# A change to a kernel

A Trainium2 kernel in raw Bass for eight cores. Each change is traced through the code before it is run; then its result is given, and at the end why.

## The inputs

From the reference program:

~~~python
kernel_name = 'mk_seq_preln_d1_jaxref_1024_888129'
def setup_inputs(seed: int = 0):
    np.random.seed(seed)
    _w = jnp.asarray
    def _L0_attn_setup():
        import jax, jax.numpy as jnp
        import numpy as np
        B, N, DIM = (2, 4096, 1024)
        H, DH, F = (16, 64, 256)
        key = jax.random.key(seed)
        ks = jax.random.split(key, 12)
        s = 1.0 / np.sqrt(DIM)
        inp = {'x': jax.random.normal(ks[0], (B, N, DIM), jnp.float32), 'Wq': jax.random.normal(ks[1], (DIM, H * DH), jnp.float32) * s, 'bq': jax.random.normal(ks[2], (H * DH,), jnp.float32) * 0.02, 'Wk': jax.random.normal(ks[3], (DIM, H * DH), jnp.float32) * s, 'bk': jax.random.normal(ks[4], (H * DH,), jnp.float32) * 0.02, 'Wv': jax.random.normal(ks[5], (DIM, H * DH), jnp.float32) * s, 'bv': jax.random.normal(ks[6], (H * DH,), jnp.float32) * 0.02, 'Wproj': jax.random.normal(ks[7], (H * DH, DIM), jnp.float32) * s, 'bproj': jax.random.normal(ks[8], (DIM,), jnp.float32) * 0.02, 'wq_feat': jax.random.normal(ks[9], (DH, F), jnp.float32) / np.sqrt(DH), 'wk_feat': jax.random.normal(ks[10], (DH, F), jnp.float32) / np.sqrt(DH)}
        return inp
    _L0_attn_in = _L0_attn_setup()
    def _L0_ffn_setup():
        import jax, jax.numpy as jnp
        import numpy as np
        D_MODEL = 1024
        D_FF = 4096
        NUM_EXPERTS = 8
        B, N = (16, 1024)
        key = jax.random.key(seed)
        ks = jax.random.split(key, 7)
        s_in = 1.0 / np.sqrt(D_MODEL)
        s_ff = 1.0 / np.sqrt(D_FF)
        return {'x': jax.random.normal(ks[0], (B, N, D_MODEL), dtype=jnp.float32), 'Wr': jax.random.uniform(ks[1], (D_MODEL, NUM_EXPERTS), jnp.float32, -s_in, s_in), 'br': jax.random.uniform(ks[2], (NUM_EXPERTS,), jnp.float32, -s_in, s_in), 'W1': jax.random.uniform(ks[3], (NUM_EXPERTS, D_MODEL, D_FF), jnp.float32, -s_in, s_in), 'b1': jax.random.uniform(ks[4], (NUM_EXPERTS, D_FF), jnp.float32, -s_in, s_in), 'W2': jax.random.uniform(ks[5], (NUM_EXPERTS, D_FF, D_MODEL), jnp.float32, -s_ff, s_ff), 'b2': jax.random.uniform(ks[6], (NUM_EXPERTS, D_MODEL), jnp.float32, -s_ff, s_ff)}
    _L0_ffn_in = _L0_ffn_setup()
    _d = {
        "L0_attn_x": _L0_attn_in["x"],
        "L0_attn_Wq": _L0_attn_in["Wq"],
        "L0_attn_bq": _L0_attn_in["bq"],
        "L0_attn_Wk": _L0_attn_in["Wk"],
        "L0_attn_bk": _L0_attn_in["bk"],
        "L0_attn_Wv": _L0_attn_in["Wv"],
        "L0_attn_bv": _L0_attn_in["bv"],
        "L0_attn_Wproj": _L0_attn_in["Wproj"],
        "L0_attn_bproj": _L0_attn_in["bproj"],
        "L0_attn_wq_feat": _L0_attn_in["wq_feat"],
        "L0_attn_wk_feat": _L0_attn_in["wk_feat"],
        "L0_ffn_Wr": _L0_ffn_in["Wr"],
        "L0_ffn_br": _L0_ffn_in["br"],
        "L0_ffn_W1": _L0_ffn_in["W1"],
        "L0_ffn_b1": _L0_ffn_in["b1"],
        "L0_ffn_W2": _L0_ffn_in["W2"],
        "L0_ffn_b2": _L0_ffn_in["b2"],
    }
    _x0 = _d["L0_attn_x"]
    _d["L0_attn_x"] = jax.random.normal(jax.random.fold_in(jax.random.key(seed), 1), (8, 8192, 1024), dtype=_x0.dtype)
    del _x0
    return _d
~~~

## The kernel

This version passes the check below. Parts that the changes do not touch are left out, as marked.

~~~python
import contextlib
import numpy as np
# ... lines 3 to 9 stand in the diff
I32 = mybir.dt.int32
AF = mybir.ActivationFunctionType
ALU = mybir.AluOpType
AXX = mybir.AxisListType.X
N_CORES = 8
SEQ = 8192
D = 1024
H = 16
FD = 256
DFF = 4096
NEXP = 8
TG = 512
NG = SEQ // TG
NSUB = SEQ // 128
NU = 8 * NG
TC = 256
NCT = SEQ // TC
# ... lines 27 to 29 left out
RING = 11
NSLOT = NU + LAG_P + 4
KB = 1024
SMALL0 = 16512
# ... lines 34 to 41 stand in the diff
F1_POS = {tf: i for i, tf in enumerate(F1_ORDER)}
F1_DONE = [max(F1_POS[(t, fc)] for fc in range(32)) + 1 for t in range(NCT)]
def build_program():
    nc = bass.Bass("TRN2", target_bir_lowering=False)
    x_d = nc.dram_tensor("x", [SEQ, D], F32, kind="ExternalInput")
    wq_d = nc.dram_tensor("wq", [D, D], F32, kind="ExternalInput")
# ... lines 48 to 63 stand in the diff
    eyef_d = nc.dram_tensor("eyef", [128, 128], F32, kind="ExternalInput")
    out_d = nc.dram_tensor("out", [SEQ, D], F32, kind="ExternalOutput")
    x1_scr = nc.dram_tensor("x1scr", [SEQ, D], F32, kind="Internal")
    xn_scr = nc.dram_tensor("xnscr", [NG, 128, 8, TG], BF16, kind="Internal")
    y_scr = nc.dram_tensor("yscr", [SEQ, D], BF16, kind="Internal")
    ds_scr = nc.dram_tensor("dsscr", [NG, H, TG], F32, kind="Internal")
    di_scr = nc.dram_tensor("discr", [NG, H, TG], F32, kind="Internal")
# ... lines 71 to 74 left out
    def small(name, shape, dt):
        n = 4 * int(np.prod(shape[1:]))
        t = at(name, shape, dt, small_at[0])
        small_at[0] += (n + 31) // 32 * 32
        assert small_at[0] <= MAIN0
        return t
    def main(name, shape, dt, kb):
        return at(name, shape, dt, MAIN0 + int(kb * KB))
    def sem(name):
        return ctx.enter_context(nc.semaphore(name))
    epscol = small("epscol", [128, 1], F32)
    eyef = small("eyef_s", [128, 128], F32)
# ... lines 87 to 105 stand in the diff
    rstd = small("rstd", [128, 4], F32)
    bsty = small("bsty", [128, 48], F32)
    mvy = small("mvy", [128, 8], F32)
    lnvy = small("lnvy", [128, 4], F32)
    rstdy = small("rstdy", [128, 4], F32)
    wk = main("wk_s", [128, 8, D], BF16, 0)
    wv = main("wv_s", [128, 8, D], BF16, 16)
    wq = main("wq_s", [128, 8, D], BF16, 32)
    wp = main("wp_s", [128, 8, D], BF16, 48)
    xnT = [main(f"xnT{i}", [128, 8, TG], BF16, 64 + 8 * i) for i in range(2)]
    kT = main("kT", [128, 8, TG], BF16, 80)
    v = [main(f"v{i}", [128, 4, H, 65], BF16, 88 + 8.125 * i) for i in range(2)]
    kp = [main(f"kp{i}", [128, 2, 1024], BF16, 104.25 + 4 * i) for i in range(2)]
    ctxacc = main("ctxacc", [65, H * FD], F32, 112.25)
    xa = [main(f"xa{i}", [128, D], F32, 128.25 + 4 * i) for i in range(8)]
    xn = [main(f"xn{i}", [128, 4, D], BF16, 160.25 + 8 * i) for i in range(2)]
    bvrep = main("bvrep_s", [128, D], F32, 176.25)
    dinvb = main("dinvb", [128, 8, TG], F32, 0)
    attT = [main(f"attT{i}", [128, 8, TG], BF16, 16 + 8 * i) for i in range(2)]
    qT = main("qT", [128, 8, TG], BF16, 80)
    xb = [main(f"xb{i}", [128, D], F32, 88 + 4 * i) for i in range(8)]
    wr = main("wr_s", [128, 512], F32, 120)
    qp = [main(f"qp{i}", [128, 2048], BF16, 128.25 + 4 * i) for i in range(RING)]
    y = [main(f"y{i}", [128, D], BF16, 172.25 + 2 * i) for i in range(8)]
    b0 = 188.25
    eye = main("eye", [128, 128], BF16, b0)
    wqf = main("wqf_s", [128, FD], BF16, b0 + 0.25)
    wkf = main("wkf_s", [128, FD], BF16, b0 + 0.75)
    ctxT = main("ctxT", [128, 32, 64], BF16, b0 + 1.25)
    ks = main("ks", [128, 32, 32], BF16, b0 + 5.25)
    bprep = main("bprep_s", [128, D], F32, b0 + 7.25)
# ... lines 137 to 160 stand in the diff
    s_wk = [sem(f"s_wk{i}") for i in range(2)]
    s_wv = [sem(f"s_wv{i}") for i in range(2)]
    s_wq = sem("s_wq")
    s_wp = sem("s_wp")
    s_ms = sem("s_memset")
    s_d = sem("s_dve_chain")
    s_xa = [sem(f"s_xa{i}") for i in range(8)]
    s_va = sem("s_va")
    s_ln = sem("s_ln")
    s_rstd = sem("s_rstd")
# ... lines 171 to 176 stand in the diff
    s_vmm = sem("s_vmm")
    s_vev = sem("s_vev")
    s_kf = sem("s_kf")
    s_kexp = sem("s_kexp")
# ... lines 181 to 187 left out
    s_qf = sem("s_qf")
# ... lines 189 to 209 left out
    s_rdve = sem("s_router_dve")
    s_rpe = sem("s_router_pe")
    s_idx = sem("s_idx")
    s_gb1 = sem("s_gb1")
    s_gb2 = sem("s_gb2")
    s_gw1 = [sem(f"s_gw1_{i}") for i in range(5)]
    s_gw2 = [sem(f"s_gw2_{i}") for i in range(4)]
    s_ytc = [sem(f"s_ytc{i}") for i in range(3)]
    s_x1c = [sem(f"s_x1c{i}") for i in range(3)]
    s_f1 = sem("s_f1")
    s_hev = sem("s_hev")
# ... lines 221 to 227 stand in the diff
                sp.wait_ge(s_aff, n - 7)
            sp.dma_start(out=xa[n % 8][:, :], in_=x_d[n * 128:(n + 1) * 128, :]
                         ).then_inc(s_xa[n % 8], 16)
        def load_xn(g):
            sp.wait_ge(s_xst[g % 2], 16 * (NG // 2))
            if g < 2:
                sp.wait_ge(s_vmm, 8 * (NG - 1 + g))
            else:
                sp.wait_ge(s_qmm, 8 * (g - 1))
            sp.dma_start(out=xnT[g % 2][:, :, :], in_=xn_scr[g]).then_inc(s_xnl[g % 2], 16)
# ... lines 238 to 258 stand in the diff
        for u in range(NSLOT + 1):
            if u % 4 == 1 and 0 <= (u - 5) // 4 < 2 * NG:
                hf = (u - 5) // 4
                g, r0 = hf // 2, 2 * (hf % 2)
# ... lines 263 to 269 left out
            if u % 4 == 3 and 0 <= (u - 7) // 4 < 2 * NG:
# ... lines 271 to 276 left out
                if hf == 0:
                    sp.wait_ge(s_kmm, NU)
                if hf >= 2:
                    sp.wait_ge(s_att, 4 * (hf - 1))
                for par in range(2):
                    sp.dma_start(out=dinvb[64 * par:64 * par + 64, h0 // 2:h0 // 2 + 4, :],
                                 in_=di_scr[g, h0 + par:h0 + 8:2, :].partition_broadcast(64)
                                 ).then_inc(s_dbc[hf % 2], 16)
            if u % 8 == 1 and 2 <= (u + 15) // 8 < NG:
# ... lines 286 to 304 left out
                sp.dma_start(out=y_scr[n * 128:(n + 1) * 128, :], in_=y[n % 8][:, :]
                             ).then_inc(s_yst[n % 8], 16)
            if u == 3:
                sp.wait_ge(s_cfin, 8)
# ... lines 309 to 314 stand in the diff
                    load_x1(sp, n)
        for t in range(NCT):
            if t + 3 < NCT:
                sp.wait_ge(s_f1, F1_DONE[t])
                load_yt(sp, t + 3)
            for n in (2 * t, 2 * t + 1):
                sp.wait_ge(s_oc, 2 * n + 2)
                sp.dma_start(out=out_d[n * 128:(n + 1) * 128, :], in_=x1c[n % 3][:, :]
# ... lines 323 to 328 left out
    def load_yt(sp, t):
        for n in (2 * t, 2 * t + 1):
            sp.wait_ge(s_yst[n % 8], 16 * (n // 8 + 1))
        sp.dma_start_transpose(out=ytc[t % 3][:, :, :], in_=y_scr[t * TC:(t + 1) * TC, :]
                               ).then_inc(s_ytc[t % 3], 16)
    def load_x1(sp, n):
        sp.wait_ge(s_x1st[n % 8], 16 * (n // 8 + 1))
        sp.dma_start(out=x1c[n % 3][:, :], in_=x1_scr[n * 128:(n + 1) * 128, :]
                     ).then_inc(s_x1c[n % 3], 16)
    def act_prog(act):
        n_ln = [0]
        def rstd_of(s_var, n_var, var, ln, out, s_out):
            act.wait_ge(s_var, n_var)
            act.activation(ln, var, AF.Ln, bias=epscol[:, :], scale=1.0).then_inc(s_ln, 1)
# ... lines 343 to 354 stand in the diff
                           ).then_inc(s_kev, 1)
        def k_exp(g, p):
            n = 8 * g + p
            for par in range(2):
# ... lines 359 to 361 left out
                act.activation(kp[p % 2][:, par, :], PF[par][:, :], AF.Exp).then_inc(s_kexp, 1)
        def q_ev(n):
            act.wait_ge(s_qmm, n + 1)
            act.activation(qT[:, n % 8, :], PK[:, :], AF.Identity,
                           bias=bqc[:, n % 8:n % 8 + 1], scale=1.0).then_inc(s_qev, 1)
        def q_exp(u, fc):
            act.wait_ge(s_qf, 2 * u + fc + 1)
            if fc == 0 and u >= RING:
                act.wait_ge(s_n, u - RING + 1)
# ... lines 371 to 384 stand in the diff
                elif p >= 1:
                    if p == 1:
                        act.wait_ge(s_const, 16 * N_CONST)
                    q_ev(p - 1)
                if p == 4 and g + 3 < NG:
                    rstd_a(g + 3)
        for u in range(NSLOT + 1):
            if u < NU:
                q_exp(u, 0)
            if u + LAG_Q < NU:
                q_ev(u + LAG_Q)
            if u < NU:
                q_exp(u, 1)
# ... lines 398 to 404 stand in the diff
                           scale=1.0).then_inc(s_hev, 1)
    def dve_prog(dve):
        n_d = [0]
        def mark(ins):
            n_d[0] += 1
            ins.then_inc(s_d, 1)
            return n_d[0]
        def stats_a(g, s):
            n = 4 * g + s
            dve.wait_ge(s_xa[n % 8], 16 * (n // 8 + 1))
            b = 12 * s
            dve.bn_stats(bst[:, b:b + 6], xa[n % 8][:, 0:512])
            c = mark(dve.bn_stats(bst[:, b + 6:b + 12], xa[n % 8][:, 512:1024]))
            dve.wait_ge(s_d, c)
            dve.bn_aggr(mv[:, 2 * s:2 * s + 2],
                        bst[:, b:b + 12].rearrange("p (a b) -> p a b", b=6)
# ... lines 421 to 440 stand in the diff
            if g == 0:
                dve.tensor_copy(dst, PC[0:65, :]).then_inc(s_cev, 1)
            else:
# ... lines 444 to 450 stand in the diff
                              bvrep[:, half * 512:half * 512 + 512]
                              .rearrange("p (a b) -> p a b", b=64), ALU.add).then_inc(s_vev, 1)
        def c_fin(p):
            pv = PT[:, 0:260].rearrange("p (a b) -> p a b", b=65)
# ... lines 455 to 457 left out
        def att(n):
# ... lines 459 to 464 left out
            dve.tensor_tensor(attT[g % 2][:, p, :], PV[:, :], dinvb[:, p, :], ALU.mult
                              ).then_inc(s_att, 1)
        def d_add(hf):
# ... lines 468 to 470 left out
            dve.tensor_scalar(dsb[:, :], PD, 1e-6, None, ALU.add).then_inc(s_dadd, 1)
# ... lines 472 to 476 left out
        def x1_ev(w):
            n, half = w // 2, w % 2
            dve.wait_ge(s_pr, w + 1)
            if half == 0:
                dve.wait_ge(s_xbp, n + 1)
            dst = xb[n % 8][:, half * 512:half * 512 + 512]
            dve.tensor_tensor(dst, PR[w % 2], dst, ALU.add).then_inc(s_x1, 1)
        def stats_y(w):
            n, half = w // 2, w % 2
# ... lines 486 to 488 left out
            c = mark(dve.bn_stats(bsty[:, b + 6 * half:b + 6 * half + 6],
                                  xb[n % 8][:, half * 512:half * 512 + 512]))
            if half == 1:
                dve.wait_ge(s_d, c)
                dve.bn_aggr(mvy[:, 2 * s:2 * s + 2],
                            bsty[:, b:b + 12].rearrange("p (a b) -> p a b", b=6)
                            ).then_inc(s_vy, 1)
        def apply_y(n):
# ... lines 497 to 501 left out
            dve.tensor_scalar(y[n % 8][:, :], xb[n % 8][:, :], mvy[:, 2 * s:2 * s + 1],
                              rstdy[:, s:s + 1], ALU.subtract, ALU.mult).then_inc(s_yaff, 1)
        dve.memset(epscol[:, :], 1e-5).then_inc(s_ms, 1)
        for i in range(2):
            dve.memset(v[i][:, :, :, 64:65], 1.0).then_inc(s_ms, 1)
# ... lines 507 to 546 stand in the diff
                    c_fin(p - 2)
        for u in range(NSLOT + 1):
            if u == 0:
                c_acc(NG - 1, 7)
# ... lines 551 to 553 left out
            if 0 <= u - LAG_P - 1 < NU:
# ... lines 555 to 558 left out
            if u % 4 == 3 and 0 <= (u - 7) // 4 < 2 * NG:
                d_rec((u - 7) // 4)
            if 0 <= u - LAG_N < NU:
                att(u - LAG_N)
            if u % 4 == 0 and 0 <= (u - 4) // 4 < 2 * NG:
                d_add((u - 4) // 4)
            if 0 <= u - LAG_P < NU:
# ... lines 566 to 568 left out
        c = mark(dve.scalar_tensor_tensor(dsb[:, :], PT[:, :], 1.0, wr[:, :], ALU.mult,
                                          ALU.mult, accum_out=part[:, :]))
        dve.wait_ge(s_d, c)
        dve.tensor_scalar(rsum[:, :], rc[:, 16:24], part[:, :], None, ALU.mult
                          ).then_inc(s_rdve, 1)
        dve.wait_ge(s_rpe, 1)
        c = mark(dve.scalar_tensor_tensor(score[:, :], PK[:, 0:8], 1.0 / SEQ, rc[:, 0:8],
                                          ALU.mult, ALU.add))
        dve.wait_ge(s_d, c)
        c = mark(dve.reduce_max(smax[:, :], score[:, :], axis=AXX))
        dve.wait_ge(s_d, c)
        c = mark(dve.tensor_scalar(cand[:, :], score[:, :], smax[:, :], -8.0, ALU.is_ge,
                                   ALU.mult))
# ... lines 582 to 593 stand in the diff
            dve.wait_ge(s_x1c[n % 3], 16 * (n // 3 + 1))
            c = mark(dve.tensor_tensor(xt[:, :], xt[:, :], b2rep[:, :], ALU.add))
            dve.wait_ge(s_d, c)
            for half in range(2):
                dve.wait_ge(s_f2, 2 * n + half + 1)
                dst = xt[:, half * 512:half * 512 + 512]
                dve.tensor_tensor(dst, P2[2 * (n % 2) + half], dst, ALU.add).then_inc(s_oc, 1)
    def pe_prog(pe):
        def t_a(g, p):
# ... lines 603 to 618 stand in the diff
                pe.wait_ge(s_wk[p // 4], 16)
            for dc in range(8):
                i_k = pe.matmul(PK[:, :], wk[:, dc, p * 128:(p + 1) * 128],
# ... lines 622 to 630 stand in the diff
                i_v = pe.matmul(PV[:, :], xnT[g % 2][:, dc, s * 128:(s + 1) * 128],
                                wv[:, dc, half * 512:half * 512 + 512],
                                start=(dc == 0), stop=(dc == 7))
            i_v.then_inc(s_vmm, 1)
        def k_feat(g, p):
# ... lines 636 to 639 left out
            for s in range(4):
                for par in range(2):
                    i_f = pe.matmul(PF[par][:, s * 256:(s + 1) * 256],
                                    kT[64 * par:64 * par + 64, p, s * 128:(s + 1) * 128],
                                    wkf[64 * par:64 * par + 64, :], start=True, stop=True)
                    if s == 3:
                        i_f.then_inc(s_kf, 1)
        def k_ctx(g, p):
# ... lines 648 to 653 left out
            for par in range(2):
                for s in range(4):
                    i_c = pe.matmul(PC[0:65, par * 256:(par + 1) * 256],
                                    v[g % 2][:, s, 2 * p + par, :],
                                    kp[p % 2][:, par, s * 256:(s + 1) * 256],
                                    start=(s == 0), stop=(s == 3))
# ... lines 660 to 668 stand in the diff
                i_t = pe.transpose(PT[:, i * 65:(i + 1) * 65], ctxacc[:, c0:c0 + 128],
                                   eyef[0:65, 0:65])
            i_t.then_inc(s_ctf, 1)
        def q_proj(n):
# ... lines 673 to 675 left out
            if n == 0:
                pe.wait_ge(s_wq, 16)
                pe.wait_ge(s_kev, NU)
            else:
                pe.wait_ge(s_qev, n)
            for dc in range(8):
                i_q = pe.matmul(PK[:, :], wq[:, dc, p * 128:(p + 1) * 128],
                                xnT[g % 2][:, dc, :], start=(dc == 0), stop=(dc == 7))
            i_q.then_inc(s_qmm, 1)
        def q_feat(u, fc):
            if fc == 0:
                pe.wait_ge(s_qev, u + 1)
            if u == 0 and fc == 0:
                pe.wait_ge(s_kexp, 2 * NU)
            else:
                pe.wait_ge(s_qexp, 2 * u + fc)
            for par in range(2):
                i_f = pe.matmul(PF[0][:, par * 512:(par + 1) * 512],
                                wqf[64 * par:64 * par + 64, fc * 128:(fc + 1) * 128],
                                qT[64 * par:64 * par + 64, u % 8, :], start=True, stop=True)
            i_f.then_inc(s_qf, 1)
        def num(n):
            p = n % 8
            if n == 0:
                pe.wait_ge(s_cfin, 8)
                pe.wait_ge(s_vev, NU)
# ... lines 702 to 704 left out
            for fc in range(2):
                for par in range(2):
                    c0 = fc * 1024 + par * 512
                    i_n = pe.matmul(PV[64 * par:64 * par + 64, :],
                                    ctxT[:, 4 * p + 2 * par + fc, :],
                                    qp[n % RING][:, c0:c0 + 512], start=(fc == 0),
                                    stop=(fc == 1))
            i_n.then_inc(s_n, 1)
        def den(i):
# ... lines 714 to 719 left out
            for fc in range(2):
                for j in range(4):
                    pair, par = 2 * i + j // 2, j % 2
                    c0 = fc * 1024 + par * 512
                    i_d = pe.matmul(PD[32 * j:32 * j + 32, :],
                                    ks[:, 4 * (pair % 8) + 2 * par + fc, :],
                                    qp[pair % RING][:, c0:c0 + 512],
                                    start=(k == 0 and fc == 0), stop=(k == 1 and fc == 1))
            i_d.then_inc(s_dmm, 1)
        def proj(w):
            g, s, half = w // 8, (w % 8) // 2, w % 2
# ... lines 731 to 736 left out
            for dc in range(8):
                i_p = pe.matmul(PR[w % 2], attT[g % 2][:, dc, s * 128:(s + 1) * 128],
                                wp[:, dc, half * 512:half * 512 + 512],
                                start=(dc == 0), stop=(dc == 7))
            i_p.then_inc(s_pr, 1)
        def y_sum(j):
# ... lines 743 to 745 left out
            for half in range(2):
                for k in range(2):
                    r0 = 32 * (half + 2 * k)
                    i_s = pe.matmul(PT[r0:r0 + 32, :], ones32[:, :],
                                    y[(2 * j + k) % 8][:, half * 512:half * 512 + 512],
                                    start=(j == 0), stop=(j == NSUB // 2 - 1))
            i_s.then_inc(s_ysm, 1)
        pe.wait_ge(s_eye, 16)
        for p in range(8):
# ... lines 755 to 763 stand in the diff
            for p in range(8):
                k_feat(g, p)
                if g + 1 < NG:
                    k_proj(g + 1, p)
                elif p >= 1:
                    q_proj(p - 1)
                if p > 0:
                    k_ctx(g, p - 1)
                elif g > 0:
# ... lines 773 to 780 stand in the diff
                    ctx_t(p - 2)
        pe.wait_ge(s_wqf, 16)
        for u in range(NSLOT):
            if u < NU:
                q_feat(u, 0)
            if u == 0:
                k_ctx(NG - 1, 7)
# ... lines 788 to 790 left out
            if u + LAG_Q < NU:
                q_proj(u + LAG_Q)
            if u < NU:
                q_feat(u, 1)
            if 0 <= u - LAG_N < NU:
                num(u - LAG_N)
            if u % 2 == 0 and 2 <= u < NU + 2:
                den((u - 2) // 2)
            if 0 <= u - LAG_P < NU:
                proj(u - LAG_P)
            w = u - LAG_P - 7
            if w >= 0 and w % 4 == 0 and w // 4 < NSUB // 2:
                y_sum(w // 4)
# ... lines 804 to 817 stand in the diff
            st, half = k // 2, k % 2
            for fc in range(fc0, fc1):
                i_f = pe.matmul(P2[k], hb[t % 3][:, fc, st * 128:(st + 1) * 128],
                                w2[fc][:, half * 512:half * 512 + 512],
                                start=(fc == 0), stop=(fc == 31))
# ... lines 823 to 829 stand in the diff
                for fc in range(c0 // 128, (c0 + cw) // 128):
                    f1(t, fc)
# ... lines 832 to 842 stand in the diff
                    f2(t, k, 0, 32)
            if t + 3 < NCT:
                pe.wait_ge(s_ytc[t % 3], 16 * ((t + 3) // 3 + 1))
# ... lines 846 to 863 stand in the diff
        for n in range(NSUB):
            pool.wait_ge(s_xb[n % 8], 16 * (n // 8 + 1))
# ... lines 866 to 895 stand in the diff
        block.vector(dve_prog)
        block.tensor(pe_prog)
        block.gpsimd(pool_prog)
# ... lines 899 to 905 left out
def _stage_inputs(L0_attn_x, L0_attn_Wq, L0_attn_bq, L0_attn_Wk, L0_attn_bk, L0_attn_Wv,
                  L0_attn_bv, L0_attn_Wproj, L0_attn_bproj, L0_attn_wq_feat,
                  L0_attn_wk_feat, L0_ffn_Wr, L0_ffn_br, L0_ffn_W1, L0_ffn_b1,
                  L0_ffn_W2, L0_ffn_b2):
    f32 = np.float32
    def c(a):
        return np.ascontiguousarray(np.asarray(a, dtype=f32))
    def rows(a):
        return np.ascontiguousarray(np.broadcast_to(c(a).reshape(1, -1), (128, a.size)))
    x = c(L0_attn_x)
    wqf = np.ascontiguousarray(np.concatenate([c(L0_attn_wq_feat)] * 2, axis=0))
    wkf = np.ascontiguousarray(np.concatenate([c(L0_attn_wk_feat)] * 2, axis=0))
    eyebf = np.eye(128, dtype=np.float32).astype(ml_dtypes.bfloat16)
    eyef = np.eye(128, dtype=f32)
    wrt = c(L0_ffn_Wr).T
    wr = np.zeros((4, 32, 512), dtype=f32)
# ... lines 922 to 942 stand in the diff
    }
    in_maps = []
    for core in range(N_CORES):
        m = dict(common)
        m["x"] = np.ascontiguousarray(x[core])
        in_maps.append(m)
    return in_maps
def kernel(**inputs):
# ... lines 951 to 953 left out
    out = np.stack([np.asarray(r["out"], dtype=np.float32) for r in res.results], axis=0)
    return out
~~~

## The check

Each version is built for the chip and then run in the instruction-level simulator with its race detector on. The run must end, and the outputs must be finite and agree with the reference within bounds. A version can fail by a data race, a semaphore race, a deadlock, NaN or inf, wrong values, a read of memory that it has not written, or a refusal by the build. The simulator fills memory that was never written with NaN and refuses most reads of bytes that still belong to an earlier tile.

## Change 1, to the kernel above

~~~diff
--- before.py
+++ after.py
@@ -3,7 +3,6 @@
 import ml_dtypes
 import concourse.bass as bass
 import concourse.mybir as mybir
-from concourse.bass import IndirectOffsetOnAxis
 from concourse.bass_utils import run_bass_kernel_spmd
 F32 = mybir.dt.float32
 BF16 = mybir.dt.bfloat16
@@ -34,8 +33,7 @@
 MAIN0 = 20352
 MAIN_END = MAIN0 + 204 * KB
 W1_BLOCKS = [(0, 512), (512, 512), (1024, 1024), (2048, 1024), (3072, 1024)]
-W1_OFF = [0, 8, 16, 24, 48, 56, 76, 84]
-W2_OFF = [92 + 2 * i for i in range(18)] + [176 + 2 * i for i in range(14)]
+W2_BLOCKS = [(0, 8), (8, 18), (18, 25), (25, 32)]
 F1_ORDER = [(t, fc) for c0, cw in W1_BLOCKS for t in range(3)
             for fc in range(c0 // 128, (c0 + cw) // 128)]
 F1_ORDER += [(t, fc) for t in range(3, NCT) for fc in range(32)]
@@ -48,16 +46,15 @@
     wk_d = nc.dram_tensor("wk", [D, D], F32, kind="ExternalInput")
     wv_d = nc.dram_tensor("wv", [D, D], F32, kind="ExternalInput")
     wp_d = nc.dram_tensor("wp", [D, D], F32, kind="ExternalInput")
-    bq_d = nc.dram_tensor("bq", [D], F32, kind="ExternalInput")
-    bk_d = nc.dram_tensor("bk", [D], F32, kind="ExternalInput")
+    bc_d = nc.dram_tensor("bcols", [128, 16], F32, kind="ExternalInput")
     bvr_d = nc.dram_tensor("bvrep", [128, D], F32, kind="ExternalInput")
     bpr_d = nc.dram_tensor("bprep", [128, D], F32, kind="ExternalInput")
     wqf_d = nc.dram_tensor("wqf", [128, FD], F32, kind="ExternalInput")
     wkf_d = nc.dram_tensor("wkf", [128, FD], F32, kind="ExternalInput")
     wr_d = nc.dram_tensor("wr", [128, 512], F32, kind="ExternalInput")
-    rc_d = nc.dram_tensor("rconst", [128, 40], F32, kind="ExternalInput")
+    rc_d = nc.dram_tensor("rconst", [128, 24], F32, kind="ExternalInput")
     w1_d = nc.dram_tensor("w1", [NEXP * D, DFF], F32, kind="ExternalInput")
-    b1_d = nc.dram_tensor("b1", [NEXP * 32, 128], F32, kind="ExternalInput")
+    b1_d = nc.dram_tensor("b1", [NEXP * 128, 32], F32, kind="ExternalInput")
     w2_d = nc.dram_tensor("w2", [NEXP * DFF, D], F32, kind="ExternalInput")
     b2_d = nc.dram_tensor("b2", [NEXP, D], F32, kind="ExternalInput")
     eye_d = nc.dram_tensor("eyebf", [128, 128], BF16, kind="ExternalInput")
@@ -87,19 +84,18 @@
     ones128 = small("ones128", [128, 128], F32)
     part = small("part", [128, 1], F32)
     ones32 = small("ones32", [128, 32], BF16)
-    rc = small("rconst_s", [128, 40], F32)
+    rc = small("rconst_s", [128, 24], F32)
     rsum = small("rsum", [128, 8], F32)
     score = small("score", [128, 8], F32)
     cand = small("cand", [128, 8], F32)
     cand2 = small("cand2", [128, 8], F32)
     smax = small("smax", [128, 1], F32)
     esel = small("esel", [128, 1], F32)
-    idxf = small("idxf", [128, 8], F32)
-    idxi = small("idxi", [128, 8], I32)
-    b1g = small("b1g", [32, 128], F32)
+    eseli = small("eseli", [128, 1], I32)
     b1selT = small("b1selT", [128, 32], F32)
-    bqc = small("bqc", [128, 8], F32)
-    bkc = small("bkc", [128, 8], F32)
+    bcols = small("bcols_s", [128, 16], F32)
+    bkc, bqc = bcols[:, 0:8], bcols[:, 8:16]
+    warm = small("warm", [128, 1], F32)
     bst = small("bst", [128, 48], F32)
     mv = small("mv", [128, 8], F32)
     lnv = small("lnv", [128, 4], F32)
@@ -137,24 +133,27 @@
     dsb = main("dsb", [128, TG], F32, b0 + 11.25)
     dre = main("dre", [64, 64], F32, b0 + 13.25)
     drr = main("drr", [64, 64], F32, b0 + 13.5)
-    ytc = [main(f"ytc{i}", [128, 8, TC], BF16, 32 + 4 * i) for i in range(3)]
-    b2rep = main("b2rep", [128, D], F32, 44)
-    x1c = [main(f"x1c{i}", [128, D], F32, 64 + 4 * i) for i in range(3)]
-    w1 = [main(f"w1_{i}", [128, DFF], BF16, o) for i, o in enumerate(W1_OFF)]
-    w2 = [main(f"w2_{i}", [128, D], BF16, o) for i, o in enumerate(W2_OFF)]
+    w1 = main("w1_s", [128, 8, DFF], BF16, 0)
+    ytc = [main(f"ytc{i}", [128, 8, TC], BF16, 64 + 4 * i) for i in range(3)]
+    x1c = [main(f"x1c{i}", [128, D], F32, 76 + 4 * i) for i in range(3)]
+    b2rep = main("b2rep", [128, D], F32, 88)
+    w2a = main("w2a", [128, 18, D], BF16, 92)
+    w2b = main("w2b", [128, 14, D], BF16, 176)
+    w2 = [w2a[:, i, :] for i in range(18)] + [w2b[:, i, :] for i in range(14)]
     hb = [main(f"hb{i}", [128, 32, TC], BF16, 128 + 16 * i) for i in range(3)]
     PF = [ctx.enter_context(nc.psum_tensor(f"pf{i}", [128, 1024], F32)) for i in range(2)]
     PK = ctx.enter_context(nc.psum_tensor("pk", [128, 512], F32))
     PV = ctx.enter_context(nc.psum_tensor("pv", [128, 512], F32))
     PC = ctx.enter_context(nc.psum_tensor("pc", [128, 512], F32))
     PT = ctx.enter_context(nc.psum_tensor("pt", [128, 512], F32))
-    PTb = PT[:, :].bitcast(BF16)
+    PTb = [b.bitcast(BF16) for b in (PT[:, :], PC[:, :], PF[1][:, 0:512], PF[1][:, 512:1024])]
     PD = PF[1][:, 0:512]
     PR = [PC[:, :], PF[1][:, 512:1024]]
     P1 = [PF[0][:, 0:256], PF[0][:, 512:768], PF[1][:, 0:256], PF[1][:, 512:768]]
     P2 = [PK[:, :], PV[:, :], PC[:, :], PT[:, :]]
     s_eye = sem("s_eye")
-    s_bk = sem("s_bk")
+    s_bc = sem("s_bcols")
+    s_bv = sem("s_bv")
     s_const = sem("s_const")
     s_wkf = sem("s_wkf")
     s_wqf = sem("s_wqf")
@@ -171,6 +170,7 @@
     s_aff = sem("s_aff")
     s_tp = sem("s_tp")
     s_tev = sem("s_tev")
+    s_xtr = [sem(f"s_xtr{i}") for i in range(2)]
     s_xst = [sem(f"s_xst{i}") for i in range(2)]
     s_kmm = sem("s_kmm")
     s_kev = sem("s_kev")
@@ -221,7 +221,7 @@
     s_f2 = sem("s_f2")
     s_oc = sem("s_oc")
     s_ost = [sem(f"s_ost{i}") for i in range(3)]
-    N_CONST = 5
+    N_CONST = 3
     def sp_prog(sp):
         def load_xa(n):
             if n >= 8:
@@ -238,21 +238,33 @@
         sp.dma_start(out=eye[:, :], in_=eye_d[:, :]).then_inc(s_eye, 16)
         for n in range(4):
             load_xa(n)
-        sp.dma_start(out=bkc[:, :], in_=bk_d.rearrange("(c p) -> p c", p=128),
-                     allow_slow_non_contiguous=True).then_inc(s_bk, 16)
+        sp.dma_start(out=bcols[:, :], in_=bc_d[:, :]).then_inc(s_bc, 16)
+        sp.wait_ge(s_wk[1], 16)
+        sp.dma_start(out=bvrep[:, :], in_=bvr_d[:, :]).then_inc(s_bv, 16)
         for n in range(4, 8):
             load_xa(n)
-        sp.dma_start(out=bvrep[:, :], in_=bvr_d[:, :]).then_inc(s_const, 16)
+        sp.wait_ge(s_wv[1], 16)
+        for n in range(8, 16):
+            load_xa(n)
         sp.dma_start(out=bprep[:, :], in_=bpr_d[:, :]).then_inc(s_const, 16)
         sp.dma_start(out=eyef[:, :], in_=eyef_d[:, :]).then_inc(s_const, 16)
         sp.dma_start(out=rc[:, :], in_=rc_d[:, :]).then_inc(s_const, 16)
-        sp.dma_start(out=bqc[:, :], in_=bq_d.rearrange("(c p) -> p c", p=128),
-                     allow_slow_non_contiguous=True).then_inc(s_const, 16)
         for g in range(NG):
-            if g + 2 < NG:
+            if 4 <= g + 2 < NG:
                 for s in range(4):
                     load_xa(4 * (g + 2) + s)
-            sp.wait_ge(s_tev, 8 * (g + 1))
+            if g < 2:
+                sp.wait_ge(s_tev, 8 * (g + 1))
+            else:
+                for s in range(4):
+                    sp.wait_ge(s_aff, 4 * g + s + 1)
+                    if s == 0:
+                        sp.wait_ge(s_kmm, 8 * (g - 1))
+                        sp.wait_ge(s_vmm, 8 * (g - 1))
+                        sp.wait_ge(s_xst[g % 2], 16 * (g // 2))
+                    sp.dma_start_transpose(out=xnT[g % 2][:, :, s * 128:(s + 1) * 128],
+                                           in_=xn[g % 2][:, s, :]).then_inc(s_xtr[g % 2], 16)
+                sp.wait_ge(s_xtr[g % 2], 64 * (g // 2))
             sp.dma_start(out=xn_scr[g], in_=xnT[g % 2][:, :, :]).then_inc(s_xst[g % 2], 16)
         load_xn(0)
         load_xn(1)
@@ -309,6 +321,7 @@
                 sp.dma_start(out=wr[:, :], in_=wr_d[:, :]).then_inc(s_wr, 16)
             if u == NU + 4:
                 sp.wait_ge(s_qmm, NU)
+                sp.wait_ge(s_qf, 2 * NU)
                 for t in range(3):
                     load_yt(sp, t)
                 for n in range(3):
@@ -343,12 +356,21 @@
             n_ln[0] += 1
             act.wait_ge(s_ln, n_ln[0])
             act.activation(out, ln, AF.Exp, bias=0.0, scale=-0.5).then_inc(s_out, 1)
+        def rstd_0(s):
+            rstd_of(s_va, s + 1, mv[:, 2 * s + 1:2 * s + 2], lnv[:, s:s + 1], rstd[:, s:s + 1],
+                    s_rstd)
         def rstd_a(g):
             rstd_of(s_va, 4 * (g + 1), mv[:, 1:8:2], lnv[:, 0:4], rstd[:, 0:4], s_rstd)
         def rstd_y(j):
             s = 2 * (j % 2)
             rstd_of(s_vy, 2 * (j + 1), mvy[:, 2 * s + 1:2 * s + 4:2], lnvy[:, s:s + 2],
                     rstdy[:, s:s + 2], s_rstdy)
+        def t_ev(g, p):
+            n, s, half = 8 * g + p, p // 2, p % 2
+            act.wait_ge(s_tp, n + 1)
+            act.activation(xnT[g][:, 4 * half:4 * half + 4, s * 128:(s + 1) * 128],
+                           PTb[n % 4][:, 0:512].rearrange("p (c t) -> p c t", t=128),
+                           AF.Copy).then_inc(s_tev, 1)
         def k_ev(g, p):
             act.wait_ge(s_kmm, 8 * g + p + 1)
             act.activation(kT[:, p, :], PK[:, :], AF.Identity, bias=bkc[:, p:p + 1], scale=1.0
@@ -371,14 +393,21 @@
             act.activation(qp[u % RING][:, fc * 1024:(fc + 1) * 1024], PF[0][:, :], AF.Exp
                            ).then_inc(s_qexp, 1)
         act.wait_ge(s_ms, 1)
-        rstd_a(0)
-        rstd_a(1)
-        act.wait_ge(s_bk, 16)
+        act.activation(warm[:, :], epscol[:, :], AF.Ln, bias=epscol[:, :], scale=1.0)
+        for s in range(4):
+            rstd_0(s)
+        for p in range(8):
+            t_ev(0, p)
+        act.wait_ge(s_bc, 16)
         for p in range(8):
             k_ev(0, p)
-        rstd_a(2)
+        rstd_a(1)
+        for p in range(8):
+            t_ev(1, p)
         for g in range(NG):
             for p in range(8):
+                if g == 0 and p == 1:
+                    rstd_a(2)
                 k_exp(g, p)
                 if g + 1 < NG:
                     k_ev(g + 1, p)
@@ -398,7 +427,7 @@
             w = u - LAG_P - 4
             if w >= 0 and w % 4 == 0 and w < NU:
                 rstd_y(w // 4)
-        act.wait_ge(s_rdve, 3)
+        act.wait_ge(s_gb1, 16)
         for n, (t, fc) in enumerate(F1_ORDER):
             act.wait_ge(s_f1, n + 1)
             act.activation(hb[t % 3][:, fc, :], P1[n % 4], AF.Relu, bias=b1selT[:, fc:fc + 1],
@@ -421,20 +450,16 @@
                         ).then_inc(s_va, 1)
         def apply_a(g, s):
             n = 4 * g + s
-            if s == 0:
-                dve.wait_ge(s_rstd, g + 1)
-            if g >= 2:
+            if g == 0:
+                dve.wait_ge(s_rstd, s + 1)
+            elif s == 0:
+                dve.wait_ge(s_rstd, g + 4)
+            if g in (2, 3):
                 dve.wait_ge(s_tp, 8 * (g - 2) + 2 * s + 2)
+            elif g >= 4 and s == 0:
+                dve.wait_ge(s_xtr[g % 2], 64 * (g // 2 - 1))
             dve.tensor_scalar(xn[g % 2][:, s, :], xa[n % 8][:, :], mv[:, 2 * s:2 * s + 1],
                               rstd[:, s:s + 1], ALU.subtract, ALU.mult).then_inc(s_aff, 1)
-        def t_ev(g, p):
-            n, s, half = 8 * g + p, p // 2, p % 2
-            dve.wait_ge(s_tp, n + 1)
-            if g >= 2 and p == 0:
-                dve.wait_ge(s_xst[g % 2], 16 * (g // 2))
-            dve.tensor_copy(xnT[g % 2][:, 4 * half:4 * half + 4, s * 128:(s + 1) * 128],
-                            PTb[:, 0:512]
-                            .rearrange("p (c t) -> p c t", t=128)).then_inc(s_tev, 1)
         def c_acc(g, p):
             dst = ctxacc[:, p * 512:(p + 1) * 512]
             dve.wait_ge(s_ctx, 8 * g + p + 1)
@@ -444,7 +469,9 @@
                 dve.wait_ge(s_cev, 8 * (g - 1) + p + 1)
                 dve.tensor_tensor(dst, PC[0:65, :], dst, ALU.add).then_inc(s_cev, 1)
         def v_ev(g, p):
-            s, half = p // 2, p % 2
+            s, half = p % 4, p // 4
+            if g == 0 and p == 0:
+                dve.wait_ge(s_bv, 16)
             dve.wait_ge(s_vmm, 8 * g + p + 1)
             dve.tensor_tensor(v[g % 2][:, s, half * 8:half * 8 + 8, 0:64],
                               PV[:, :].rearrange("p (a b) -> p a b", b=64),
@@ -507,40 +534,34 @@
         dve.memset(ks[:, :, :], 0.0).then_inc(s_ms, 1)
         dve.memset(ones128[:, :], 1.0).then_inc(s_ms, 1)
         dve.memset(ones32[:, :], 1.0).then_inc(s_ms, 1)
-        for s in range(4):
+        stats_a(0, 0)
+        for s in range(1, 4):
             stats_a(0, s)
-        for s in range(4):
-            apply_a(0, s)
-        for p in range(8):
-            t_ev(0, p)
+            apply_a(0, s - 1)
+        apply_a(0, 3)
         for s in range(4):
             stats_a(1, s)
         for s in range(4):
             apply_a(1, s)
         for p in range(8):
-            t_ev(1, p)
-        dve.wait_ge(s_const, 16 * N_CONST)
-        for s in range(4):
-            stats_a(2, s)
-        for p in range(8):
             v_ev(0, p)
             if p >= 4:
-                apply_a(2, p - 4)
+                stats_a(2, p - 4)
         for g in range(NG):
             for p in range(8):
-                if g + 3 < NG:
-                    if p < 4:
-                        stats_a(g + 3, p)
-                    else:
-                        apply_a(g + 3, p - 4)
                 if p > 0:
                     c_acc(g, p - 1)
                 elif g > 0:
                     c_acc(g - 1, 7)
                 if g + 1 < NG:
                     v_ev(g + 1, p)
-                if g + 2 < NG:
-                    t_ev(g + 2, p)
+                if g == 0 and 1 <= p < 5:
+                    apply_a(2, p - 1)
+                if g + 3 < NG:
+                    if p < 4:
+                        stats_a(g + 3, p)
+                    else:
+                        apply_a(g + 3, p - 4)
                 if g == NG - 1 and p >= 2:
                     if p == 2:
                         dve.wait_ge(s_ms, 5)
@@ -582,12 +603,7 @@
         dve.wait_ge(s_d, c)
         c = mark(dve.tensor_tensor(cand2[:, :], cand[:, :], rc[:, 8:16], ALU.add))
         dve.wait_ge(s_d, c)
-        c = mark(dve.tensor_reduce(esel[:, :], cand2[:, :], AXX, ALU.min))
-        dve.wait_ge(s_d, c)
-        dve.scalar_tensor_tensor(idxf[:, :], rc[:, 24:32], esel[:, :], rc[:, 32:40], ALU.mult,
-                                 ALU.add).then_inc(s_rdve, 1)
-        dve.wait_ge(s_rpe, 2)
-        dve.tensor_copy(b1selT[:, :], PV[:, 0:32]).then_inc(s_rdve, 1)
+        dve.tensor_reduce(esel[:, :], cand2[:, :], AXX, ALU.min).then_inc(s_rdve, 1)
         dve.wait_ge(s_gb2, 16)
         for n in range(NSUB):
             xt = x1c[n % 3]
@@ -603,16 +619,18 @@
             n, s, half = 8 * g + p, p // 2, p % 2
             if half == 0:
                 pe.wait_ge(s_aff, 4 * g + s + 1)
-            if n >= 1:
-                pe.wait_ge(s_tev, n)
+            if n >= 4:
+                pe.wait_ge(s_tev, n - 3)
             for c in range(4):
                 c0 = (4 * half + c) * 128
-                i_t = pe.transpose(PTb[:, c * 128:(c + 1) * 128],
+                i_t = pe.transpose(PTb[n % 4][:, c * 128:(c + 1) * 128],
                                    xn[g % 2][:, s, c0:c0 + 128], eye[:, :])
             i_t.then_inc(s_tp, 1)
         def k_proj(g, p):
-            if p == 0:
+            if p == 0 and g < 2:
                 pe.wait_ge(s_tev, 8 * (g + 1))
+            elif p == 0:
+                pe.wait_ge(s_xtr[g % 2], 64 * (g // 2))
             if 8 * g + p >= 1:
                 pe.wait_ge(s_kev, 8 * g + p)
             if g == 0 and p % 4 == 0:
@@ -622,9 +640,9 @@
                                 xnT[g % 2][:, dc, :], start=(dc == 0), stop=(dc == 7))
             i_k.then_inc(s_kmm, 1)
         def v_proj(g, p):
-            s, half = p // 2, p % 2
-            if g == 0 and p < 2:
-                pe.wait_ge(s_wv[p], 16)
+            s, half = p % 4, p // 4
+            if g == 0 and s == 0:
+                pe.wait_ge(s_wv[half], 16)
             if 8 * g + p >= 1:
                 pe.wait_ge(s_vev, 8 * g + p)
             for dc in range(8):
@@ -660,9 +678,7 @@
             i_c.then_inc(s_ctx, 1)
         def ctx_t(p):
             pe.wait_ge(s_cev, 8 * (NG - 1) + p + 1)
-            if p == 0:
-                pe.wait_ge(s_tev, NU)
-            else:
+            if p >= 1:
                 pe.wait_ge(s_cfin, p)
             for i in range(4):
                 c0 = p * 512 + i * 128
@@ -755,9 +771,10 @@
             t_a(0, p)
         for p in range(8):
             k_proj(0, p)
+        for p in range(8):
             t_a(1, p)
-        for p in range(8):
             v_proj(0, p)
+        pe.wait_ge(s_tev, 16)
         pe.wait_ge(s_wkf, 16)
         pe.wait_ge(s_ms, 3)
         for g in range(NG):
@@ -773,8 +790,6 @@
                     k_ctx(g - 1, 7)
                 if g + 1 < NG:
                     v_proj(g + 1, p)
-                if g + 2 < NG:
-                    t_a(g + 2, p)
                 if g == NG - 1 and p >= 2:
                     if p == 2:
                         pe.wait_ge(s_const, 16 * N_CONST)
@@ -804,14 +819,12 @@
         pe.wait_ge(s_rdve, 1)
         pe.matmul(PK[:, 0:8], ones128[:, :], rsum[:, :], start=True, stop=True
                   ).then_inc(s_rpe, 1)
-        pe.wait_ge(s_gb1, 16)
-        pe.transpose(PV[:, 0:32], b1g[:, :], eyef[0:32, 0:32]).then_inc(s_rpe, 1)
         def f1(t, fc):
             n = F1_POS[(t, fc)]
             if n >= 4:
                 pe.wait_ge(s_hev, n - 3)
             for dc in range(8):
-                i_f = pe.matmul(P1[n % 4], w1[dc][:, fc * 128:(fc + 1) * 128],
+                i_f = pe.matmul(P1[n % 4], w1[:, dc, fc * 128:(fc + 1) * 128],
                                 ytc[t % 3][:, dc, :], start=(dc == 0), stop=(dc == 7))
             i_f.then_inc(s_f1, 1)
         def f2(t, k, fc0, fc1):
@@ -823,7 +836,7 @@
             if fc1 == 32:
                 i_f.then_inc(s_f2, 1)
         for b, (c0, cw) in enumerate(W1_BLOCKS):
-            pe.wait_ge(s_gw1[b], 16 * 8)
+            pe.wait_ge(s_gw1[b], 16)
             for t in range(3):
                 if b == 0:
                     pe.wait_ge(s_ytc[t], 16)
@@ -832,11 +845,10 @@
         for t in range(NCT):
             pe.wait_ge(s_hev, F1_DONE[t])
             if t == 0:
-                pe.wait_ge(s_rdve, 3)
-                for q in range(4):
-                    pe.wait_ge(s_gw2[q], 16 * 8)
+                for q, (f0, f1e) in enumerate(W2_BLOCKS):
+                    pe.wait_ge(s_gw2[q], 16)
                     for k in range(4):
-                        f2(0, k, 8 * q, 8 * q + 8)
+                        f2(0, k, f0, f1e)
             else:
                 for k in range(4):
                     pe.wait_ge(s_oc, 4 * (t - 1) + k + 1)
@@ -846,18 +858,21 @@
                 for fc in range(32):
                     f1(t + 3, fc)
     def pool_prog(pool):
+        pool.wait_ge(s_xa[1], 16)
         for i in range(2):
             pool.dma_start(out=wk[:, :, i * 512:(i + 1) * 512],
                            in_=wk_d.rearrange("(dc p) c -> p dc c", p=128)
                            [:, :, i * 512:(i + 1) * 512]).then_inc(s_wk[i], 16)
+        pool.dma_start(out=wkf[:, :], in_=wkf_d[:, :]).then_inc(s_wkf, 16)
         for i in range(2):
             pool.dma_start(out=wv[:, :, i * 512:(i + 1) * 512],
                            in_=wv_d.rearrange("(dc p) c -> p dc c", p=128)
                            [:, :, i * 512:(i + 1) * 512]).then_inc(s_wv[i], 16)
-        pool.dma_start(out=wkf[:, :], in_=wkf_d[:, :]).then_inc(s_wkf, 16)
         pool.dma_start(out=wqf[:, :], in_=wqf_d[:, :]).then_inc(s_wqf, 16)
+        pool.wait_ge(s_kmm, 32)
         pool.dma_start(out=wq[:, :, :], in_=wq_d.rearrange("(dc p) c -> p dc c", p=128)
                        ).then_inc(s_wq, 16)
+        pool.wait_ge(s_kmm, 48)
         pool.dma_start(out=wp[:, :, :], in_=wp_d.rearrange("(dc p) c -> p dc c", p=128)
                        ).then_inc(s_wp, 16)
         pool.wait_ge(s_const, 16 * N_CONST)
@@ -866,30 +881,29 @@
             pool.tensor_tensor(xb[n % 8][:, :], xb[n % 8][:, :], bprep[:, :], ALU.add
                                ).then_inc(s_xbp, 1)
         pool.wait_ge(s_rdve, 2)
-        pool.tensor_copy(idxi[:, :], idxf[:, :]).then_inc(s_idx, 1)
+        pool.tensor_copy(eseli[:, :], esel[:, :]).then_inc(s_idx, 1)
         pool.wait_ge(s_idx, 1)
-        pool.indirect_dma_start(out=b1g[:, :], out_offset=None, in_=b1_d[:, :],
-                                in_offset=IndirectOffsetOnAxis(ap=idxi[0:32, 3:4], axis=0)
-                                ).then_inc(s_gb1, 16)
+        e = pool.value_load(eseli[0:1, 0:1])
+        pool.dma_start(out=b1selT[:, :],
+                       in_=b1_d.rearrange("(e p) f -> p e f", p=128)[:, bass.ds(e, 1), :]
+                       ).then_inc(s_gb1, 16)
         for i in range(8):
             pool.wait_ge(s_x1st[i], 16 * (NSUB // 8))
+        w1_src = w1_d.rearrange("(k p) f -> p k f", p=128)
+        w2_src = w2_d.rearrange("(k p) c -> p k c", p=128)
         for b, (c0, cw) in enumerate(W1_BLOCKS):
-            view = w1_d.rearrange("r (b c) -> (r b) c", c=cw)
-            col = 0 if cw == 512 else 1
-            for dc in range(8):
-                pool.indirect_dma_start(
-                    out=w1[dc][:, c0:c0 + cw], out_offset=None, in_=view,
-                    in_offset=IndirectOffsetOnAxis(ap=idxi[:, col:col + 1], axis=0),
-                    element_offset=dc * 128 * DFF + c0).then_inc(s_gw1[b], 16)
-        pool.indirect_dma_start(out=b2rep[:, :], out_offset=None, in_=b2_d[:, :],
-                                in_offset=IndirectOffsetOnAxis(ap=idxi[:, 4:5], axis=0)
-                                ).then_inc(s_gb2, 16)
+            pool.dma_start(out=w1[:, :, c0:c0 + cw],
+                           in_=w1_src[:, bass.ds(e * 8, 8), c0:c0 + cw]
+                           ).then_inc(s_gw1[b], 16)
+        pool.dma_start(out=b2rep[:, :],
+                       in_=b2_d[bass.ds(e, 1), :].partition_broadcast(128)
+                       ).then_inc(s_gb2, 16)
         for i in range(8):
             pool.wait_ge(s_yst[i], 16 * (NSUB // 8))
-        for fc in range(32):
-            pool.indirect_dma_start(out=w2[fc][:, :], out_offset=None, in_=w2_d[:, :],
-                                    in_offset=IndirectOffsetOnAxis(ap=idxi[:, 2:3], axis=0),
-                                    element_offset=fc * 128 * D).then_inc(s_gw2[fc // 8], 16)
+        for q, (f0, f1e) in enumerate(W2_BLOCKS):
+            dst = w2a[:, f0:f1e, :] if f1e <= 18 else w2b[:, f0 - 18:f1e - 18, :]
+            pool.dma_start(out=dst, in_=w2_src[:, bass.ds(e * 32 + f0, f1e - f0), :]
+                           ).then_inc(s_gw2[q], 16)
     with nc.Block() as block:
         block.sync(sp_prog)
         block.scalar(act_prog)
@@ -922,21 +936,20 @@
     for j in range(4):
         wr[j, 0:NEXP] = wrt[:, (j % 2) * 512:(j % 2) * 512 + 512]
     wr = wr.reshape(128, 512)
-    rconst = np.zeros((128, 40), dtype=f32)
+    rconst = np.zeros((128, 24), dtype=f32)
     rconst[:, 0:8] = c(L0_ffn_br)[None, :]
     rconst[:, 8:16] = np.arange(8, dtype=f32)[None, :] + 8.0
-    rconst[:, 24:29] = np.array([8.0 * D, 4.0 * D, DFF, 32.0, 1.0], dtype=f32)[None, :]
-    rconst[:, 32:36] = (np.arange(128, dtype=f32)[:, None]
-                        * np.array([8.0, 4.0, 1.0, 1.0], dtype=f32)[None, :])
     for j in range(4):
         rconst[32 * j:32 * j + NEXP, 16:24] = np.eye(NEXP, dtype=f32)
     common = {
         "wq": c(L0_attn_Wq), "wk": c(L0_attn_Wk), "wv": c(L0_attn_Wv),
-        "wp": c(L0_attn_Wproj), "bq": c(L0_attn_bq), "bk": c(L0_attn_bk),
+        "wp": c(L0_attn_Wproj), "bcols": np.ascontiguousarray(np.concatenate(
+            [c(L0_attn_bk).reshape(8, 128).T, c(L0_attn_bq).reshape(8, 128).T], axis=1)),
         "bvrep": rows(L0_attn_bv), "bprep": rows(L0_attn_bproj),
         "wqf": wqf, "wkf": wkf, "wr": wr, "rconst": rconst,
         "w1": c(L0_ffn_W1).reshape(NEXP * D, DFF),
-        "b1": c(L0_ffn_b1).reshape(NEXP * 32, 128),
+        "b1": np.ascontiguousarray(c(L0_ffn_b1).reshape(NEXP, 32, 128).transpose(0, 2, 1)
+                                   ).reshape(NEXP * 128, 32),
         "w2": c(L0_ffn_W2).reshape(NEXP * DFF, D),
         "b2": c(L0_ffn_b2).reshape(NEXP, D),
         "eyebf": eyebf, "eyef": eyef,
~~~

### Trace

1. Hunks in order.
- Constants: `W1_OFF`/`W2_OFF` go, `W2_BLOCKS` comes. Inputs: `bcols`, `rconst` at 24 columns, `b1` as [1024, 32].
- Small buffers: `eseli`, `bcols`, `warm`. Late layout: `w1` 0-64, `ytc` 64-76, `x1c` 76-88, `b2rep` 88-92, `w2a` 92-128, `w2b` 176-204.
- PSUM: `PTb` becomes four banks (PT, PC, the two halves of PF[1]).
- Semaphores: `s_bc`, `s_bv`, `s_xtr`; `N_CONST` 3.
- SP: new load order, DMA transposes for g >= 2.
- ACT: `rstd_0`, `t_ev`, and `rstd_a(2)` moved into the main loop.
- DVE: `apply_a` waits, `v_ev` order, `stats_a`/`apply_a` rescheduled, `esel` final.
- PE: `t_a` on four banks, `k_proj`/`v_proj` waits, `b1` transpose gone.
- Pool: `value_load` and dynamic-slice DMAs replace indirect ones.
- Host: staging matches.

2. Do the late buffers collide with live ones? `w1` covers `dinvb`, `attT`, `wq`, `wp`. Pool waits `s_rdve` 2, which follows the router; that reads the whole y sum in PT, so every `apply_y` is behind it. It also waits all of `s_x1st`, behind every projection. `x1c` 76-88 covers `xnT[1]` and `qT`; SP waits `s_qmm` NU and the added `sp.wait_ge(s_qf, 2 * NU)`, the last reader of `qT`. `b2rep` covers `xb[0]`, whose readers precede the router. `w2b` covers `y` and waits `s_yst`. These close.

3. Does the router tail count correctly? `rsum` gives `s_rdve` 1, the min reduction gives 2, and Pool waits 2. `b1` row e*128+p, column f holds b1[e, 128f+p], matching `b1selT[:, fc]`. Slices `e*8` and `e*32+f0` in units of 128 rows name expert e. Each W1 semaphore gets one DMA, so 16. Closed.

4. Do four transpose banks conflict at start-up? `t_a` n waits `s_tev` n-3, so the bank's former occupant has been evacuated. PC and PF[1] are next used by context and feature matmuls, behind `pe.wait_ge(s_tev, 16)`. `v_proj` uses PV, `k_proj` PK. Closed.

5. Do the SP transposes protect their buffers? For g=2: `s_aff` 9..12 for the sources, `s_kmm` and `s_vmm` 8 for readers of `xnT[0]`, `s_xst[0]` 16 for its store. `k_proj(2,0)` waits `s_xtr[0]` 64, four increments of 16. For g=4, `apply_a(4,0)` waits the same 64 before rewriting `xn[0]`; last trip g=15 uses 448, seven groups of 64. All transposes are issued from SP, one stream as the Trainium skill's DMA page defines it. Closed.

6. Can start-up hang? Pool waits `s_xa[1]`, loaded first. SP waits `s_wk[1]`, then `s_wv[1]`, neither needing the later loads. `load_xa(8..15)` waits `s_aff` 1..8, supplied by groups 0 and 1. Pool waits `s_kmm` 32 and 48 only after `wv` and `wkf` were issued. No cycle appears.

7. The statistics buffer `mv` is [128, 8], two columns per s, with a single copy for all groups. In group 0, `stats_a(0,s)` then `apply_a(0,s-1)` touch different columns, and `rstd_0(s)` waits `s_va` s+1. Before `stats_a(1,0)`, `apply_a(0,3)` has waited `s_rstd` 4. Group 1: `apply_a(1,0)` waits `s_rstd` 5, from `rstd_a(1)`. `stats_a(2,0..3)` follow in the `v_ev(0,p)` loop, after ACT has finished reading group 1. Closed up to here, with `s_va` at 12.

8. Main loop at g=0 on DVE, run by hand. p=0: `c_acc` nothing, `v_ev(1,0)`, the condition `g == 0 and 1 <= p < 5` false, then `g + 3 < NG` true and `p < 4`, so `stats_a(3, 0)`. Its `bn_aggr` writes `mv[:, 0:2]`. p=1: `c_acc(0,0)`, `v_ev(1,1)`, `apply_a(2,0)`, `stats_a(3,1)`. Thus group 3's statistics enter columns 0:2 before `apply_a(2,0)` reads them. The same holds for s=1: `stats_a(3,1)` at p=1, `apply_a(2,1)` at p=2; and for s=2 and s=3.

9. Who else reads these columns? ACT's `rstd_a(2)`, now at `if g == 0 and p == 1`, behind `k_exp(0,0)` and `k_ev(1,0)`. It waits `s_va` 12 and reads `mv[:, 1:8:2]` through the Ln. Does DVE wait for that read before `stats_a(3,0)`? The waits ahead of it are `s_vmm` 9 in `v_ev(1,0)` and `s_xa[4]` 32 in `stats_a`. `s_vmm` 9 needs PE's `k_proj(1,0)`, which waits `s_kev` 8, set by `k_ev(0,7)`, earlier on ACT than `rstd_a(2)`. `s_xa[4]` 32 is load 12, gated by `s_aff` 5, a group 1 event. The first `s_rstd` 6 wait is in `apply_a(2,0)`, one step after the write. So DVE's write of column 1 and ACT's read of it have nothing ordering them.

10. Could an omitted line in `k_feat` supply the order? A feature matmul for (0,0) can depend only on ACT work before `k_exp(0,0)`, since that exp consumes it; ACT's `rstd_a(2)` comes after that exp. The hidden line cannot wait on it without a hang. The race stands.

11. Later trips: at g=1, `stats_a(4,0)` follows `apply_a(3,3)` from g=0, p=7, which followed `s_rstd` 7. The `mv` overlap is confined to group 2 against group 3.

12. How large is the numeric effect? `mv` holds mean and variance over 1024 standard normal values; two tokens differ by about 0.04 in mean and a few per cent in scale. `apply_a(2,s)` certainly takes another token's mean. That is finite and small, 512 tokens out of 8192 per core, and may or may not pass the bounds. The unordered ACT read against the DVE write is seen by the detector on any schedule, and it occurs early in the run.

13. Ranking: the data race on `mv` comes first, wrong values second; the routes for hang, NaN and build refusal showed nothing. The forecast is a race report between the group 3 `bn_aggr` write and the group 2 Ln read.

Verdict before the run: it fails with a data race (chance of passing: 4 in 100).

### Result

The version failed with a data race.

~~~text
RaceCondition: Single-core race (core 0)
WRITE(mv_60) without proper synchronization with prior op READ(mv_60) which is Activation instruction #39, but this WRITE is only synchronized with Activation instructions through #35.
Prior Instruction I-1829 : ACT Activation out=[dt.float32@lnv_61_set:[[4, 128], [1, 4]]] in=[dt.float32@mv_60_set+1:[[8, 128], [2, 4]], dt.float32@epscol_43_set:[[1, 128], [1, 1]], 1, 0] func=ActivationFunctionType.Ln  update:S[s_ln]++1
Current Instruction I-5923 : DVE BNStatsAggregate out=[dt.float32@mv_60_set:[[8, 128], [1, 2]]] in=[dt.float32@bst_59_set:[[48, 128], [1, 12]]]  update:S[s_va]++1
~~~

## Trying a fix

Steps 8 and 9 found this: I-5923, the aggregate of `stats_a(3, 0)`, writes `mv` columns 0:2 synchronized with Activation only through #35, while `rstd_a(2)`'s Ln, #39, reads column 1. Each `stats_a(3, s)` must follow `apply_a(2, s)`, the first of which waits `s_rstd` 6.

~~~diff
--- before.py
+++ after.py
@@ -558,7 +558,9 @@
                 if g == 0 and 1 <= p < 5:
                     apply_a(2, p - 1)
+                    stats_a(3, p - 1)
                 if g + 3 < NG:
                     if p < 4:
-                        stats_a(g + 3, p)
+                        if g > 0:
+                            stats_a(g + 3, p)
                     else:
                         apply_a(g + 3, p - 4)
~~~

`apply_a(2, 0)` waits `s_rstd` 6, so every group 3 aggregate follows the Ln read and its own column's apply. `s_va` still reaches 16, now at p=4, before `apply_a(3, 0)` waits `s_rstd` 7. ACT's `rstd_a(3)` needs only PE and DVE work from earlier steps, so no cycle appears. Later groups are untouched. The main risk is a second fault in the large change, hidden by this early stop. Chance of passing: 82 in 100.

The patched version passed the check.

The run confirms that ordering group 3's statistics behind group 2's applies ends the reported race and brings no hang; the patched version was not run on a chip. It cures the fault and gives up one trip of lead for `stats_a(3, s)`. Restoring `rstd_a(2)` and `apply_a(2, s)` before the loop would undo part of the change. The forecast's "work from earlier steps" is false: `s_va` 16 comes from DVE's p=4, behind PE's p=4 work.

## Why change 1 failed

The rule, from the code: a single-copy buffer may be rewritten only after its last reader, on whichever engine that reader runs. The passing kernel kept it by running `apply_a(2, p - 4)`, behind `s_rstd` 3, before the loop, so group 3's statistics came later in DVE's own order. A chip is harmed: DVE's own order puts group 3's mean into `apply_a(2, s)` in any run.

The trace in hindsight. Steps 8 and 9 decided it, with the right buffer and pair. Step 9 named `s_kev` 8 as the order behind `s_vmm` 9; a stronger one, `s_tev` 16, covers ACT through `t_ev(1, 7)` and still falls short of the Ln. Not noticed by the trace or the try: the single `rstd` had a like overlap. `rstd_a(3)` needed only `s_va` 16, reached at p = 3, while `apply_a(2, 3)` reads `rstd` at p = 4; likely a second race, not run alone. The patched version closes it too, because `stats_a(3, 3)`, which supplies the sixteenth count, now follows `apply_a(2, 3)`. Step 12's wrong means for 512 tokens follow from the code; their size against the bounds was not run.

To carry over. When a software pipeline is rescheduled so that one stage moves later, list each single-copy buffer between the stages and check, in the first trips, that the next group's write still follows the last group's readers on both engines.
